# A change to a kernel

A Trainium2 kernel in Tile for eight cores. Each change is traced through the code before it is run; then its result is given, and at the end why.

## The inputs

From the reference program:

~~~python
kernel_name = 'mk_cond_seq_d1_seqx_r2_d9c5c8'
~~~

The reference program's inputs, by name, type and shape, before any split over the cores:

~~~text
x: bfloat16 [2, 2048, 512]
cond_1024: bfloat16 [2, 512]
L0_cond_Wc: bfloat16 [512, 3072]
L0_cond_bc: bfloat16 [3072]
L0_cond_Wq: bfloat16 [512, 512]
L0_cond_bq: bfloat16 [512]
L0_cond_Wk: bfloat16 [512, 512]
L0_cond_bk: bfloat16 [512]
L0_cond_Wv: bfloat16 [512, 512]
L0_cond_bv: bfloat16 [512]
L0_cond_Wo: bfloat16 [512, 512]
L0_cond_bo: bfloat16 [512]
L0_cond_W1: bfloat16 [512, 2048]
L0_cond_b1: bfloat16 [2048]
L0_cond_W2: bfloat16 [2048, 512]
L0_cond_b2: bfloat16 [512]
~~~

## The kernel

This version passes the check below.

~~~python
import contextlib
from concourse import bass, mybir
from concourse.libnrt import (
    TRN2_NUM_CORES_PER_NODE,
    PhysicalAddress,
    get_dma_mask_from_physical,
    logical_to_physical_core_id,
)
from concourse.kernels.custom_comms.operand import DstId, remote_transfer
BF = mybir.dt.bfloat16
F32 = mybir.dt.float32
ALU = mybir.AluOpType
AF = mybir.ActivationFunctionType
ET = mybir.EngineType
NODE = TRN2_NUM_CORES_PER_NODE
GROUPS = [list(range(8))]
S = 2048
H = 512
EPS = 1e-5
QB = 512
NQB = S // QB
NCH = 4
PSUM = bass.MemoryType.PSUM
def input_shard_spec():
    return {}
def _phys(arm, rank):
    node_id_4 = arm.node_id_4
    lg = arm.logical % NODE
    return logical_to_physical_core_id(lg - lg % 8 + rank, node_id_4 & 1, trn_type="TRN2")
def _pick(ps, pd, taken, n):
    free = get_dma_mask_from_physical(ps, pd) & ~taken
    mine = [e for e in range(16) if free >> e & 1][:n]
    assert len(mine) == n, (ps, pd, hex(free))
    return sum(1 << e for e in mine)
def kernel(tc, ins, outs):
    nc = tc.nc
    out = outs[0]
    ins = {k: v[(slice(None),) * len(v.shape)] for k, v in ins.items()}
    x = ins["x"].rearrange("b s f -> (b s) f")
    Wc, bc = ins["L0_cond_Wc"], ins["L0_cond_bc"]
    cond = ins["cond_1024"]
    Wq, Wk, Wv, Wo = (ins["L0_cond_W" + n] for n in "qkvo")
    bq, bk, bv, bo = (ins["L0_cond_b" + n] for n in "qkvo")
    W1, b1, W2, b2 = (ins["L0_cond_" + n] for n in ("W1", "b1", "W2", "b2"))
    pid = nc.sync.partition_id()
    bat = nc.sync.snap(pid // 4)
    grp = nc.sync.snap(pid % 4)
    es = contextlib.ExitStack()
    with es:
        es.enter_context(tc.manual_schedule(engines={ET.PE, ET.Activation, ET.SP, ET.DVE, ET.Pool}))
        cst = es.enter_context(tc.tile_pool(name="cst", bufs=1))
        sm = es.enter_context(tc.tile_pool(name="sm", bufs=6))
        pp = es.enter_context(tc.tile_pool(name="pp", bufs=6))
        yp = es.enter_context(tc.tile_pool(name="yp", bufs=2))
        ps_s = es.enter_context(tc.tile_pool(name="ps_s", bufs=3, space=PSUM))
        ps_a = es.enter_context(tc.tile_pool(name="ps_a", bufs=1, space=PSUM))
        ps_m = es.enter_context(tc.tile_pool(name="ps_m", bufs=1, space=PSUM))
        early = contextlib.ExitStack()
        def T(shape, dt, name):
            return cst.tile(shape, dt, name=name)
        def mm(o, l, r, a, z, **kw):
            nc.tensor.matmul(o, l, r, start=a, stop=z, **kw)
        def bank(shape, dt):
            return ps_m.tile(shape, dt, name="ps")
        kT = [T([128, 512], BF, f"kT{c}") for c in range(NCH)]
        kS = [T([128, 512], BF, f"kS{c}") for c in range(NCH)]
        qT = [T([128, 512], BF, f"qT{c}") for c in range(NCH)]
        qS = [T([128, 512], BF, f"qS{c}") for c in range(NCH)]
        va = [T([128, 4, 4, 33], BF, f"va{c}") for c in range(NCH)]
        xnT = [T([128, 4, 512], BF, f"xnT{c}") for c in range(NCH)]
        wcg = T([128, 4, 4 * H], BF, "wcg")
        wo = T([128, 4, H], BF, "wo")
        w1 = T([128, 4, 2048], BF, "w1")
        w2 = T([128, 16, H], BF, "w2")
        b1T = T([128, 16], BF, "b1T")
        bcT = T([128, 24], BF, "bcT")
        bcast = T([128, 4, H], BF, "bcast")
        xo = T([128, NQB, H], BF, "xo")
        gath = T([128, NQB, 8, H], BF, "gath")
        yall = T([128, NQB, 4, 128], BF, "yall")
        bqkv = T([128, 3], BF, "bqkv")
        wmk = T([128, 4, 192], BF, "wmk")
        wmq = T([128, 4, 192], BF, "wmq")
        wmv = T([128, 4, 128], BF, "wmv")
        cT = T([128, 4], BF, "cT")
        xs = early.enter_context(tc.tile_pool(name="xs", bufs=16))
        ea = early.enter_context(tc.tile_pool(name="ea", bufs=1))
        xw = early.enter_context(tc.tile_pool(name="xw", bufs=4))
        wca = ea.tile([128, 4, 1024], BF, name="wca")
        wqkv = [ea.tile([128, 4, 128], BF, name=f"w{n}") for n in "qkv"]
        Wcv = Wc.rearrange("(k p) n -> p k n", p=128)
        bcv = bc.rearrange("(j p) -> p j", p=128)
        nc.scalar.dma_start(out=wca[:, :, 0:512], in_=Wcv[:, :, 0:512])
        tiny = T([128, 1], F32, "tiny")
        nc.vector.memset(tiny[:], 0.0)
        nc.scalar.activation(tiny[:], tiny[:], AF.Exp)
        nc.scalar.dma_start(out=wca[:, :, 512:1024], in_=Wcv[:, :, 512:1024])
        xt = {}
        def load_x(t):
            xt[t] = xs.tile([128, H], BF, name="xx")
            nc.sync.dma_start(out=xt[t][:], in_=x[bass.ds(bat * S + t * 128, 128), :])
        def load_w(i, W):
            nc.sync.dma_start(out=wqkv[i][:], in_=W.rearrange("(k p) n -> p k n", p=128)[:, :, bass.ds(grp * 128, 128)])
        load_x(0)
        nc.sync.dma_start(out=cT[:], in_=cond[bass.ds(bat, 1), :].rearrange("o (k p) -> p (o k)", p=128))
        for t in range(1, 4):
            load_x(t)
        nc.sync.dma_start(out=bcT[:, 0:8], in_=bcv[:, 0:8])
        load_w(1, Wk)
        load_w(0, Wq)
        for i, bb in ((1, bk), (0, bq), (2, bv)):
            nc.sync.dma_start(out=bqkv[:, i:i + 1], in_=bb[bass.ds(grp * 128, 128)].unsqueeze(1))
        load_x(4)
        load_x(5)
        load_w(2, Wv)
        for t in range(6, 16):
            load_x(t)
        ident = T([128, 128], BF, "ident")
        nc.gpsimd.memset(ident[:], 0.0)
        nc.gpsimd.affine_select(out=ident[:], in_=ident[:], compare_op=ALU.not_equal, fill=1.0,
                                base=0, pattern=[[-1, 128]], channel_multiplier=1)
        mhalf = T([128, 4], F32, "mhalf")
        nc.gpsimd.memset(mhalf[:], -0.5)
        for c in range(NCH):
            nc.gpsimd.memset(va[c][:, :, :, 32:33], 1.0)
        warm = T([128, 512], BF, "warm")
        def warmup(n):
            ps = bank([128, 512], F32)
            for _ in range(n):
                mm(ps[:], warm[:, 0:128], warm[:], True, True)
        c6T = T([128, 24], F32, "c6T")
        def cond_cols(j0, j1, w, wo_):
            ps = bank([128, 512], F32)
            for j in range(j0, j1):
                for k in range(4):
                    mm(ps[:, j - j0:j - j0 + 1], w[:, k, j * 128 - wo_:(j + 1) * 128 - wo_], sT[:, k:k + 1], k == 0, k == 3)
            nc.vector.tensor_add(c6T[:, j0:j1], ps[:, 0:j1 - j0], bcT[:, j0:j1])
        def stats(src, mv):
            st = sm.tile([128, 6], F32, name="st")
            nc.vector.bn_stats(st[:], src)
            nc.vector.bn_aggr(mv, st[:])
        def rstd(mv, rs, n):
            ve = sm.tile([128, 4], F32, name="ve")
            nc.vector.tensor_scalar_add(ve[:, 0:n], mv, EPS)
            nc.gpsimd.tensor_tensor(rs, ve[:, 0:n], mhalf[:, 0:n], op=ALU.pow)
        xnt = {}
        lnp = {}
        def ln_stats(p):
            mv = sm.tile([128, 4, 2], F32, name="mv")
            rs = sm.tile([128, 4], F32, name="rs")
            for i in range(2):
                stats(xt[2 * p + i][:], mv[:, i])
            rstd(mv[:, 0:2, 1], rs[:, 0:2], 2)
            lnp[p] = mv, rs
        def ln_norm(p, e1):
            mv, rs = lnp[p]
            for i, eng in ((0, nc.vector), (1, e1)):
                xnt[2 * p + i] = xw.tile([128, H], BF, name="xn")
                eng.tensor_scalar(xnt[2 * p + i][:], xt[2 * p + i][:], mv[:, i, 0:1], rs[:, i:i + 1],
                                  op0=ALU.subtract, op1=ALU.mult)
        def transposes(pt, t0):
            for i in range(2):
                for k in range(4):
                    nc.tensor.transpose(pt[:, k, i * 128:(i + 1) * 128], xnt[t0 + i][:, k * 128:(k + 1) * 128], ident[:])
        nc.vector.memset(warm[:], 0.0)
        warmup(16)
        mv0 = sm.tile([128, 4, 2], F32, name="mv")
        rs0 = sm.tile([128, 4], F32, name="rs")
        lnp[0] = mv0, rs0
        stats(xt[0][:], mv0[:, 0])
        stats(xt[1][:], mv0[:, 1])
        rstd(mv0[:, 0:2, 1], rs0[:, 0:2], 2)
        ec = T([128, 4], F32, "ec")
        nc.scalar.activation(ec[:], cT[:], AF.Exp, scale=-1.0)
        nc.vector.tensor_scalar_add(ec[:], ec[:], 1.0)
        rc = T([128, 4], F32, "rc")
        nc.vector.reciprocal(rc[:], ec[:])
        sT = T([128, 4], BF, "sT")
        nc.vector.tensor_mul(sT[:], rc[:], cT[:])
        stats(xt[2][:], mv0[:, 2])
        ln_norm(0, nc.vector)
        stats(xt[3][:], mv0[:, 3])
        rstd(mv0[:, 2:4, 1], rs0[:, 2:4], 2)
        lnp[1] = mv0[:, 2:4], rs0[:, 2:4]
        pt0 = ps_s.tile([128, 2, 4, 256], BF, name="sp")
        transposes(pt0[:, 0], 0)
        nc.scalar.activation(xnT[0][:, :, 0:256], pt0[:, 0], AF.Copy)
        cond_cols(0, 8, wca, 0)
        sc1 = T([128, 4], F32, "sc1")
        nc.vector.tensor_scalar_add(sc1[:], c6T[:, 4:8], 1.0)
        shb = T([128, 4], BF, "shb")
        nc.vector.tensor_copy(shb[:], c6T[:, 0:4])
        ln_norm(1, nc.vector)
        transposes(pt0[:, 1], 2)
        warmup(3)
        psb = bank([128, 512], F32)
        for i in (1, 0, 2):
            for k in range(4):
                mm(psb[:, i:i + 1], wqkv[i][:, k], shb[:, k:k + 1], k == 0, k == 3)
        cqkv = T([128, 3], F32, "cqkv")
        for k in range(4):
            nc.scalar.activation(wmq[:, k, 0:128], wqkv[0][:, k], AF.Copy, scale=sc1[:, k:k + 1])
        for k in range(4):
            nc.vector.tensor_scalar_mul(wmk[:, k, 0:128], wqkv[1][:, k], sc1[:, k:k + 1])
        nc.vector.tensor_copy(xnT[0][:, :, 256:512], pt0[:, 1])
        nc.vector.tensor_add(cqkv[:], psb[:, 0:3], bqkv[:])
        for k in range(4):
            nc.gpsimd.tensor_scalar_mul(wmv[:, k], wqkv[2][:, k], sc1[:, k:k + 1])
        def proj(ps, w, o, c):
            for k in range(4):
                mm(ps, w[:, k, o:o + 128], xnT[c][:, k], k == 0, k == 3)
        warmup(3)
        pkq = ps_s.tile([128, 2, 512], F32, name="sp")
        proj(pkq[:, 0], wmk, 0, 0)
        proj(pkq[:, 1], wmq, 0, 0)
        ln_stats(2)
        nc.vector.tensor_scalar_add(kT[0][:], pkq[:, 0], cqkv[:, 1:2])
        nc.scalar.activation(qT[0][:], pkq[:, 1], AF.Identity, bias=cqkv[:, 0:1])
        nc.gpsimd.tensor_copy(wmq[:, :, 128:192], wmq[:, :, 0:64])
        nc.vector.tensor_copy(wmk[:, :, 128:192], wmk[:, :, 0:64])
        ln_norm(2, nc.vector)
        ln_stats(3)
        def v_proj(c):
            ps = bank([128, 4, 128], F32)
            for t in range(4):
                for k in range(4):
                    mm(ps[:, t], xnT[c][:, k, t * 128:(t + 1) * 128], wmv[:, k], k == 0, k == 3)
            nc.vector.tensor_copy(va[c][:, :, :, 0:32], ps[:].rearrange("p t (h d) -> p t h d", h=4))
        def chunk_T(c, h):
            pt = bank([128, 4, 256], BF)
            transposes(pt, c * 4 + 2 * h)
            nc.vector.tensor_copy(xnT[c][:, :, h * 256:(h + 1) * 256], pt[:])
        def dup(dst, src):
            nc.sync.dma_start(out=dst[64:128, :], in_=src[0:64, :])
            nc.sync.dma_start(out=dst[0:64, :], in_=src[64:128, :])
        def chunk_K(c):
            ps = bank([128, 512], F32)
            proj(ps[:], wmk, 0, c)
            nc.vector.tensor_scalar_add(kT[c][:], ps[:], cqkv[:, 1:2])
            dup(kS[c], kT[c])
        def chunk_Q(c):
            ps = bank([128, 512], F32)
            proj(ps[:], wmq, 0, c)
            nc.vector.tensor_scalar_add(qT[c][:], ps[:], cqkv[:, 0:1])
            dup(qS[c], qT[c])
        seq = [(0, pr, 4 * c + 2 * d, c == 0 and d == 0, d == 1, c) for c in range(4) for pr in range(2) for d in range(2)]
        seq += [(q, pr, 2 * d, d == 0, d == 7, None) for q in range(1, NQB) for pr in range(2) for d in range(8)]
        seq = [(q, pr, kt, kt == 0 or (c is not None and kt % 4 == 0), last, c) for q, pr, kt, _, last, c in seq]
        NIT = len(seq)
        slots = {}
        ptl = {}
        accs = {}
        accS = [T([128, 4, 2, 33], F32, f"accS{p}") for p in range(2)]
        ys = {}
        def qk(j):
            q, pr, kt, _, _, _ = seq[j]
            a = ps_s.tile([128, 2, 512], F32, name="sp")
            b = yield_slot = None
            slots[j] = [a, None]
            return a
        def qk_mm(tile_, q, pr, kt, odd, plain):
            own = (pr == 0) != odd or plain
            if plain:
                base = pr * 64
            else:
                base = 64 if odd else 0
            k_, q_ = (kT, qT) if own else (kS, qS)
            for h in range(2):
                r = base + h * 32
                mm(tile_[:, h], k_[kt // 4][r:r + 32, (kt % 4) * 128:(kt % 4 + 1) * 128], q_[q][r:r + 32, :], True, True,
                   tile_position=(r, 0))
        def emit_qk(j):
            q, pr, kt, _, _, _ = seq[j]
            plain = j == 0
            a = ps_s.tile([128, 2, 512], F32, name="sp")
            b = ps_s.tile([128, 2, 512], F32, name="sp")
            qk_mm(a, q, pr, kt, False, plain)
            qk_mm(b, q, pr, kt + 1, True, plain)
            slots[j] = [a, b]
        def emit_exp(j, i):
            p = pp.tile([128, 2, 512], BF, name="p")
            nc.scalar.activation(p[:], slots[j][i][:], AF.Exp, scale=1.0 / 32.0)
            ptl[j, i] = p
        def emit_pv(j):
            q, pr, kt0, first, last, c = seq[j]
            if first:
                accs[0] = ps_a.tile([128, 4, 2, 33], F32, name="acc")
            acc = accs[0]
            for i in range(2):
                kt = kt0 + i
                p = ptl.pop((j, i))
                for h in range(2):
                    for s in range(4):
                        mm(acc[:, s, h], p[:, h, s * 128:(s + 1) * 128], va[kt // 4][:, kt % 4, pr * 2 + h],
                           first and i == 0 and h == 0 and s == 0, last and i == 1, skip_group_check=True)
            if not last:
                return
            if q not in ys:
                ys[q] = yp.tile([128, 4, 4, 32], BF, name="y")
            y = ys[q]
            src = acc
            if c is not None:
                if c == 0:
                    nc.vector.tensor_copy(accS[pr][:], acc[:])
                else:
                    nc.vector.tensor_add(accS[pr][:], acc[:], accS[pr][:])
                if c < 3:
                    return
                src = accS[pr]
            rl = sm.tile([128, 4, 2, 1], F32, name="rl")
            nc.vector.reciprocal(rl[:], src[:, :, :, 32:33])
            nc.vector.tensor_mul(y[:, :, pr * 2:pr * 2 + 2], src[:, :, :, 0:32], rl[:].broadcast_to([128, 4, 2, 32]))
        st = {}
        def y_T(q):
            pt = bank([128, 4, 128], BF)
            for s in range(4):
                nc.tensor.transpose(pt[:, s], ys[q][:, s].rearrange("p h d -> p (h d)"), ident[:])
            yT = yp.tile([128, 4, 128], BF, name="yT")
            nc.vector.tensor_scalar_add(yT[:], pt[:], cqkv[:, 2:3])
            exchange(q, yT)
        def exchange(q, yT):
            tcc = st["cc"]
            arr = tcc.sems[q]
            for arm in tc.SwitchCoreId([ET.Pool], n=4 * NODE):
                rank = arm.logical % 8
                me = arm.pa.phys
                taken = 0
                trs = []
                for s in range(4):
                    pd = _phys(arm, rank // 4 * 4 + s)
                    m = _pick(me, pd, taken, 4)
                    taken |= m
                    pa = PhysicalAddress.from_phys(pd)
                    trs.append(remote_transfer(dst_ids=[DstId(rid=arm.pa.rid, pnc=pa.pnc)], dma_engine_mask=m,
                                               remote_sem=arr.sem, src=yT[:, s], dst=yall[:, q, rank % 4]))
                tcc.remote_dma_fused(trs)
            tcc.wait_inc(arr, 16, acquire=[yall[:, q]])
        def gather(q, ot):
            tcc = st["cc"]
            arr = tcc.sems[4 + q]
            for arm in tc.SwitchCoreId([ET.Pool], n=4 * NODE):
                rank = arm.logical % 8
                pd = _phys(arm, 0)
                m = _pick(arm.pa.phys, pd, 0, 8)
                pa = PhysicalAddress.from_phys(pd)
                tcc.remote_dma_fused([remote_transfer(dst_ids=[DstId(rid=arm.pa.rid, pnc=pa.pnc)], dma_engine_mask=m,
                                                      remote_sem=arr.sem, src=ot[:], dst=gath[:, q, rank])])
                if rank == 0 and q == NQB - 1:
                    tcc.wait_inc(arr, 64, acquire=[gath[:, q]])
            if q == NQB - 1:
                store(q)
        def gather_wait(q):
            for arm in tc.SwitchCoreId([ET.Pool], n=4 * NODE):
                if arm.logical % 8 == 0:
                    st["cc"].wait_inc(st["cc"].sems[4 + q], 64, acquire=[gath[:, q]])
            store(q)
        def store(q):
            for b in range(2):
                nc.sync.dma_start(out=out[b, q * QB:(q + 1) * QB, :].rearrange("(s p) f -> p s f", p=128),
                                  in_=gath[:, q, b * 4:b * 4 + 4])
        def mlp(q):
            d = {}
            wk = st["wk"]
            def wo_mm():
                ps = bank([128, 512], F32)
                for g in range(4):
                    mm(ps[:], yall[:, q, g], wo[:, g], g == 0, g == 3)
                x1 = d["x1"] = wk.tile([128, H], F32, name="x1")
                nc.vector.tensor_add(x1[:], ps[:], xo[:, q])
                mv = sm.tile([128, 4, 2], F32, name="mv")
                rs = sm.tile([128, 4], F32, name="rs")
                stats(x1[:], mv[:, 0])
                rstd(mv[:, 0:1, 1], rs[:, 0:1], 1)
                xn = d["xn"] = wk.tile([128, H], BF, name="xn2")
                nc.vector.tensor_scalar(xn[:], x1[:], mv[:, 0, 0:1], rs[:, 0:1], op0=ALU.subtract, op1=ALU.mult)
                nc.vector.tensor_add(x1[:], x1[:], gbias[:, 1])
            def tr():
                xn = d["xn"]
                pt = bank([128, 4, 128], BF)
                for k in range(4):
                    nc.tensor.transpose(pt[:, k], xn[:, k * 128:(k + 1) * 128], ident[:])
                xm = d["xm"] = wk.tile([128, 4, 128], BF, name="xm")
                for k in range(4):
                    nc.vector.tensor_scalar(xm[:, k], pt[:, k], st["sc2"][:, k:k + 1], c6T[:, 12 + k:13 + k],
                                            op0=ALU.mult, op1=ALU.add)
                d["hb"] = wk.tile([128, 16, 128], F32, name="hb")
            def w1_mm(m4, ph=None):
                ph = bank([128, 4, 128], F32) if ph is None else ph.rearrange("p (m t) -> p m t", m=4)
                for mmi in range(4):
                    m = m4 * 4 + mmi
                    for k in range(4):
                        mm(ph[:, mmi], w1[:, k, m * 128:(m + 1) * 128], d["xm"][:, k], k == 0, k == 3)
                nc.vector.tensor_tensor(d["hb"][:, m4 * 4:m4 * 4 + 4], ph[:],
                                        b1T[:, m4 * 4:m4 * 4 + 4].unsqueeze(2).broadcast_to([128, 4, 128]), op=ALU.add)
            def gelu(a, z):
                if "hT" not in d:
                    d["hT"] = wk.tile([128, 16, 128], BF, name="hT")
                nc.scalar.activation(d["hT"][:, a:z], d["hb"][:, a:z], AF.Gelu)
            def w2_mm(i, n):
                if i == 0:
                    d["po"] = bank([128, 512], F32)
                for m in range(16 * i // n, 16 * (i + 1) // n):
                    mm(d["po"][:], d["hT"][:, m], w2[:, m], m == 0, m == 15)
                if i == n - 1:
                    ot = wk.tile([128, H], BF, name="ot")
                    nc.vector.tensor_add(ot[:], d["po"][:], d["x1"][:])
                    gather(q, ot)
            return wo_mm, tr, w1_mm, gelu, w2_mm
        wl = {}
        def load_gates(i):
            if i == 0:
                for a in range(2):
                    nc.sync.dma_start(out=wcg[:, :, a * 1024:(a + 1) * 1024], in_=Wcv[:, :, 1024 + a * 1024:2048 + a * 1024])
                nc.sync.dma_start(out=bcT[:, 8:24], in_=bcv[:, 8:24])
                for i_, src in enumerate((bc[1024:1536], bc[2560:3072], bo, b2)):
                    nc.sync.dma_start(out=bcast[:, i_], in_=src.unsqueeze(0).broadcast_to([128, H]))
            else:
                nc.sync.dma_start(out=wo[:], in_=Wo.rearrange("(k p) n -> p k n", p=128))
                for a in range(2):
                    nc.sync.dma_start(out=w1[:, :, a * 1024:(a + 1) * 1024],
                                      in_=W1.rearrange("(k p) n -> p k n", p=128)[:, :, a * 1024:(a + 1) * 1024])
                for a in range(2):
                    nc.sync.dma_start(out=w2[:, a * 8:a * 8 + 8],
                                      in_=W2.rearrange("(k p) n -> p k n", p=128)[:, a * 8:a * 8 + 8])
                nc.sync.dma_start(out=b1T[:], in_=b1.rearrange("(j p) -> p j", p=128))
                for q in range(NQB):
                    nc.sync.dma_start(out=xo[:, q], in_=x[bass.ds(bat * S + q * QB + grp * 128, 128), :])
        gb = T([128, 2, H], BF, "gb")
        gbias = T([128, 2, H], BF, "gbias")
        sTb = T([128, 4, 128], BF, "sTb")
        nc.gpsimd.tensor_copy(sTb[:], sT[:].unsqueeze(2).broadcast_to([128, 4, 128]))
        def cond2():
            cond_cols(12, 20, wcg, 1024)
            sc2 = st["sc2"] = T([128, 4], F32, "sc2")
            nc.vector.tensor_scalar_add(sc2[:], c6T[:, 16:20], 1.0)
        def gate(i):
            c0 = (0, 1536)[i]
            ps = bank([128, 512], F32)
            for k in range(4):
                mm(ps[:], sTb[:, k], wcg[:, k, c0:c0 + H], k == 0, k == 3)
            nc.vector.tensor_add(gb[:, i], ps[:], bcast[:, i])
            nc.vector.tensor_mul(gbias[:, i], gb[:, i], bcast[:, 2 + i])
            if i == 0:
                for k in range(4):
                    nc.vector.tensor_mul(wo[:, k], wo[:, k], gb[:, 0])
                for q in range(NQB):
                    nc.vector.tensor_add(xo[:, q], xo[:, q], gbias[:, 0])
            else:
                for k in range(16):
                    nc.gpsimd.tensor_mul(w2[:, k], w2[:, k], gb[:, 1])
        forced = {}
        def at(it, fn, *a):
            forced.setdefault(it, []).append((fn, a))
        for c in range(1, NCH):
            b0 = 4 * (c - 1)
            at(b0, chunk_K, c)
            at(b0 + 1, v_proj, c)
            if c < 3:
                at(b0 + 2, chunk_T, c + 1, 0)
                at(b0 + 3, chunk_T, c + 1, 1)
        pend = []
        def bg(start, gap, cost, fn, *a):
            pend.append((start, gap, cost, fn, a))
        bg(8, 1, 0.6, cond2)
        bg(10, 1, 1.05, chunk_Q, 1)
        bg(11, 1, 1.05, gate, 0)
        bg(12, 1, 1.05, gate, 1)
        bg(13, 1, 1.05, chunk_Q, 2)
        bg(14, 1, 1.05, chunk_Q, 3)
        bg(17, 1, 0.3, y_T, 0)
        def open_late():
            early.close()
            st["wk"] = es.enter_context(tc.tile_pool(name="wk", bufs=2))
            st["cc"] = es.enter_context(tc.collective(replica_groups=GROUPS, shared_outs=[yall[:], gath[:]], sems=2 * NQB))
        ms = {}
        def add_mlp(q, start):
            def first():
                ms[q] = mlp(q)
                ms[q][0]()
            bg(start, 1, 1.05, first)
            bg(0, 3, 0.3, lambda: ms[q][1]())
            for m4 in range(4):
                bg(0, 2 if m4 == 0 else 1, 1.05, lambda m4=m4: ms[q][2](m4))
            if m4 == 3:
                bg(0, 1, 0.0, lambda: ms[q][3](0, 16))
                for i in range(4):
                    bg(0, 2 if i == 0 else 1, 1.05, lambda i=i: ms[q][4](i, 4))
        add_mlp(0, 21)
        bg(33, 1, 0.3, y_T, 1)
        add_mlp(1, 37)
        bg(49, 1, 0.3, y_T, 2)
        bg(0, 1, 0, gather_wait, 0)
        add_mlp(2, 53)
        at(60, gather_wait, 1)
        emit_qk(0)
        psw = ps_s.tile([128, 2, 512], F32, name="sp")
        proj(psw[:, 0], wmk, 64, 0)
        proj(psw[:, 1], wmq, 64, 0)
        swb = T([128, 2], F32, "swb")
        nc.sync.dma_start(out=swb[64:128, :], in_=cqkv[0:64, 0:2])
        nc.sync.dma_start(out=swb[0:64, :], in_=cqkv[64:128, 0:2])
        nc.vector.tensor_scalar_add(kS[0][:], psw[:, 0], swb[:, 1:2])
        nc.vector.tensor_scalar_add(qS[0][:], psw[:, 1], swb[:, 0:1])
        v_proj(0)
        ln_norm(3, nc.vector)
        chunk_T(1, 0)
        chunk_T(1, 1)
        ln_stats(4)
        after = {0: [(ln_norm, 4), (ln_stats, 5)], 1: [(ln_norm, 5)], 3: [(ln_stats, 6)], 4: [(ln_norm, 6), (ln_stats, 7)],
                 5: [(ln_norm, 7)]}
        def zero_gath(i):
            nc.gpsimd.memset(gath[:, i // 8, i % 8], 0.0)
        last_it = -10
        spent = 0.0
        for j in range(NIT + 1):
            if j < NIT:
                emit_exp(j, 0)
            if j + 1 < NIT:
                emit_qk(j + 1)
            if j < NIT:
                emit_exp(j, 1)
            if j >= 1:
                emit_pv(j - 1)
            for fn, a in forced.get(j, ()):
                fn(*a)
            for fn, p in after.get(j, ()):
                if fn is ln_norm:
                    fn(p, nc.gpsimd)
                else:
                    fn(p)
            if j == 4:
                load_gates(0)
            if j == 9:
                load_gates(1)
            if 7 <= j < 15:
                for i in range(4 * (j - 7), 4 * (j - 7) + 4):
                    zero_gath(i)
            if j == 15:
                open_late()
            spent = max(spent - 0.85, -0.9)
            while pend and j >= pend[0][0] and j - last_it >= pend[0][1] and spent < 0.3:
                _, _, cost, fn, a = pend.pop(0)
                fn(*a)
                last_it = j
                spent += cost
        y_T(3)
        for _, _, _, fn, a in pend:
            fn(*a)
        warmup(6)
        wo_mm, tr, w1_mm, gelu, w2_mm = mlp(3)
        wo_mm()
        gather_wait(2)
        warmup(10)
        tr()
        warmup(2)
        for m4 in range(4):
            w1_mm(m4, ps_s.tile([128, 2, 512], F32, name="sp")[:, 0])
        for m4 in range(4):
            gelu(m4 * 4, m4 * 4 + 4)
        w2_mm(0, 1)
~~~

## The check

Each version is built for the chip and then run in the instruction-level simulator with its race detector on. The run must end, and the outputs must be finite and agree with the reference within bounds. A version can fail by a data race, a semaphore race, a deadlock, NaN or inf, wrong values, a read of memory that it has not written, or a refusal by the build. The simulator fills memory that was never written with NaN and refuses most reads of bytes that still belong to an earlier tile. Tile gives a tile its slot at its first write; tiles of one tag take their slots in the order in which the code first writes them, while other ready work may be reordered; a deadlock over slots is found when the kernel is built.

## Change 1, to the kernel above

~~~diff
--- before.py
+++ after.py
@@ -79,8 +79,8 @@
         gath = T([128, NQB, 8, H], BF, "gath")
         yall = T([128, NQB, 4, 128], BF, "yall")
         bqkv = T([128, 3], BF, "bqkv")
-        wmk = T([128, 4, 192], BF, "wmk")
-        wmq = T([128, 4, 192], BF, "wmq")
+        wmk = T([128, 4, 128], BF, "wmk")
+        wmq = T([128, 4, 128], BF, "wmq")
         wmv = T([128, 4, 128], BF, "wmv")
         cT = T([128, 4], BF, "cT")
         xs = early.enter_context(tc.tile_pool(name="xs", bufs=16))
@@ -94,7 +94,6 @@
         tiny = T([128, 1], F32, "tiny")
         nc.vector.memset(tiny[:], 0.0)
         nc.scalar.activation(tiny[:], tiny[:], AF.Exp)
-        nc.scalar.dma_start(out=wca[:, :, 512:1024], in_=Wcv[:, :, 512:1024])
         xt = {}
         def load_x(t):
             xt[t] = xs.tile([128, H], BF, name="xx")
@@ -105,6 +104,7 @@
         nc.sync.dma_start(out=cT[:], in_=cond[bass.ds(bat, 1), :].rearrange("o (k p) -> p (o k)", p=128))
         for t in range(1, 4):
             load_x(t)
+        nc.sync.dma_start(out=wca[:, :, 512:1024], in_=Wcv[:, :, 512:1024])
         nc.sync.dma_start(out=bcT[:, 0:8], in_=bcv[:, 0:8])
         load_w(1, Wk)
         load_w(0, Wq)
@@ -124,8 +124,9 @@
         for c in range(NCH):
             nc.gpsimd.memset(va[c][:, :, :, 32:33], 1.0)
         warm = T([128, 512], BF, "warm")
+        wps = [ps_a.tile([128, 512], F32, name="acc")]
         def warmup(n):
-            ps = bank([128, 512], F32)
+            ps = wps[0]
             for _ in range(n):
                 mm(ps[:], warm[:, 0:128], warm[:], True, True)
         c6T = T([128, 24], F32, "c6T")
@@ -185,14 +186,15 @@
         pt0 = ps_s.tile([128, 2, 4, 256], BF, name="sp")
         transposes(pt0[:, 0], 0)
         nc.scalar.activation(xnT[0][:, :, 0:256], pt0[:, 0], AF.Copy)
+        warmup(4)
         cond_cols(0, 8, wca, 0)
         sc1 = T([128, 4], F32, "sc1")
         nc.vector.tensor_scalar_add(sc1[:], c6T[:, 4:8], 1.0)
         shb = T([128, 4], BF, "shb")
         nc.vector.tensor_copy(shb[:], c6T[:, 0:4])
         ln_norm(1, nc.vector)
+        warmup(2)
         transposes(pt0[:, 1], 2)
-        warmup(3)
         psb = bank([128, 512], F32)
         for i in (1, 0, 2):
             for k in range(4):
@@ -209,15 +211,13 @@
         def proj(ps, w, o, c):
             for k in range(4):
                 mm(ps, w[:, k, o:o + 128], xnT[c][:, k], k == 0, k == 3)
-        warmup(3)
+        warmup(4)
         pkq = ps_s.tile([128, 2, 512], F32, name="sp")
         proj(pkq[:, 0], wmk, 0, 0)
         proj(pkq[:, 1], wmq, 0, 0)
         ln_stats(2)
         nc.vector.tensor_scalar_add(kT[0][:], pkq[:, 0], cqkv[:, 1:2])
         nc.scalar.activation(qT[0][:], pkq[:, 1], AF.Identity, bias=cqkv[:, 0:1])
-        nc.gpsimd.tensor_copy(wmq[:, :, 128:192], wmq[:, :, 0:64])
-        nc.vector.tensor_copy(wmk[:, :, 128:192], wmk[:, :, 0:64])
         ln_norm(2, nc.vector)
         ln_stats(3)
         def v_proj(c):
@@ -238,6 +238,7 @@
             proj(ps[:], wmk, 0, c)
             nc.vector.tensor_scalar_add(kT[c][:], ps[:], cqkv[:, 1:2])
             dup(kS[c], kT[c])
+            load_gates(c)
         def chunk_Q(c):
             ps = bank([128, 512], F32)
             proj(ps[:], wmq, 0, c)
@@ -271,7 +272,7 @@
                    tile_position=(r, 0))
         def emit_qk(j):
             q, pr, kt, _, _, _ = seq[j]
-            plain = j == 0
+            plain = j < 4
             a = ps_s.tile([128, 2, 512], F32, name="sp")
             b = ps_s.tile([128, 2, 512], F32, name="sp")
             qk_mm(a, q, pr, kt, False, plain)
@@ -312,7 +313,10 @@
             nc.vector.tensor_mul(y[:, :, pr * 2:pr * 2 + 2], src[:, :, :, 0:32], rl[:].broadcast_to([128, 4, 2, 32]))
         st = {}
         def y_T(q):
-            pt = bank([128, 4, 128], BF)
+            if q == NQB - 1:
+                pt = ps_s.tile([128, 2, 8, 128], BF, name="sp")[:, 0, 0:4]
+            else:
+                pt = bank([128, 4, 128], BF)
             for s in range(4):
                 nc.tensor.transpose(pt[:, s], ys[q][:, s].rearrange("p h d -> p (h d)"), ident[:])
             yT = yp.tile([128, 4, 128], BF, name="yT")
@@ -371,6 +375,9 @@
                 rs = sm.tile([128, 4], F32, name="rs")
                 stats(x1[:], mv[:, 0])
                 rstd(mv[:, 0:1, 1], rs[:, 0:1], 1)
+                d["mv"] = mv, rs
+            def norm2():
+                x1, (mv, rs) = d["x1"], d["mv"]
                 xn = d["xn"] = wk.tile([128, H], BF, name="xn2")
                 nc.vector.tensor_scalar(xn[:], x1[:], mv[:, 0, 0:1], rs[:, 0:1], op0=ALU.subtract, op1=ALU.mult)
                 nc.vector.tensor_add(x1[:], x1[:], gbias[:, 1])
@@ -405,26 +412,28 @@
                     ot = wk.tile([128, H], BF, name="ot")
                     nc.vector.tensor_add(ot[:], d["po"][:], d["x1"][:])
                     gather(q, ot)
-            return wo_mm, tr, w1_mm, gelu, w2_mm
+            return wo_mm, tr, w1_mm, gelu, w2_mm, norm2
         wl = {}
+        W1v = W1.rearrange("(k p) n -> p k n", p=128)
+        W2v = W2.rearrange("(k p) n -> p k n", p=128)
         def load_gates(i):
             if i == 0:
-                for a in range(2):
-                    nc.sync.dma_start(out=wcg[:, :, a * 1024:(a + 1) * 1024], in_=Wcv[:, :, 1024 + a * 1024:2048 + a * 1024])
+                nc.sync.dma_start(out=wcg[:, :, 0:1024], in_=Wcv[:, :, 1024:2048])
+            elif i == 1:
+                nc.sync.dma_start(out=wcg[:, :, 1024:2048], in_=Wcv[:, :, 2048:3072])
                 nc.sync.dma_start(out=bcT[:, 8:24], in_=bcv[:, 8:24])
                 for i_, src in enumerate((bc[1024:1536], bc[2560:3072], bo, b2)):
                     nc.sync.dma_start(out=bcast[:, i_], in_=src.unsqueeze(0).broadcast_to([128, H]))
+            elif i == 2:
+                nc.sync.dma_start(out=wo[:], in_=Wo.rearrange("(k p) n -> p k n", p=128))
+                nc.sync.dma_start(out=w1[:, :, 0:1024], in_=W1v[:, :, 0:1024])
             else:
-                nc.sync.dma_start(out=wo[:], in_=Wo.rearrange("(k p) n -> p k n", p=128))
-                for a in range(2):
-                    nc.sync.dma_start(out=w1[:, :, a * 1024:(a + 1) * 1024],
-                                      in_=W1.rearrange("(k p) n -> p k n", p=128)[:, :, a * 1024:(a + 1) * 1024])
-                for a in range(2):
-                    nc.sync.dma_start(out=w2[:, a * 8:a * 8 + 8],
-                                      in_=W2.rearrange("(k p) n -> p k n", p=128)[:, a * 8:a * 8 + 8])
-                nc.sync.dma_start(out=b1T[:], in_=b1.rearrange("(j p) -> p j", p=128))
                 for q in range(NQB):
                     nc.sync.dma_start(out=xo[:, q], in_=x[bass.ds(bat * S + q * QB + grp * 128, 128), :])
+                nc.sync.dma_start(out=b1T[:], in_=b1.rearrange("(j p) -> p j", p=128))
+                nc.sync.dma_start(out=w1[:, :, 1024:2048], in_=W1v[:, :, 1024:2048])
+                for a in range(2):
+                    nc.sync.dma_start(out=w2[:, a * 8:a * 8 + 8], in_=W2v[:, a * 8:a * 8 + 8])
         gb = T([128, 2, H], BF, "gb")
         gbias = T([128, 2, H], BF, "gbias")
         sTb = T([128, 4, 128], BF, "sTb")
@@ -446,18 +455,27 @@
                 for q in range(NQB):
                     nc.vector.tensor_add(xo[:, q], xo[:, q], gbias[:, 0])
             else:
-                for k in range(16):
-                    nc.gpsimd.tensor_mul(w2[:, k], w2[:, k], gb[:, 1])
+                pass
+        def scale_w2(a):
+            for k in range(4 * a, 4 * a + 4):
+                nc.vector.tensor_mul(w2[:, k], w2[:, k], gb[:, 1])
         forced = {}
         def at(it, fn, *a):
             forced.setdefault(it, []).append((fn, a))
-        for c in range(1, NCH):
-            b0 = 4 * (c - 1)
-            at(b0, chunk_K, c)
-            at(b0 + 1, v_proj, c)
-            if c < 3:
-                at(b0 + 2, chunk_T, c + 1, 0)
-                at(b0 + 3, chunk_T, c + 1, 1)
+        at(0, v_proj, 0)
+        at(0, chunk_T, 1, 0)
+        at(0, ln_norm, 3, nc.vector)
+        at(0, chunk_T, 1, 1)
+        at(1, chunk_K, 1)
+        at(2, v_proj, 1)
+        at(2, chunk_T, 2, 0)
+        at(3, chunk_T, 2, 1)
+        at(4, chunk_K, 2)
+        at(5, v_proj, 2)
+        at(6, chunk_T, 3, 0)
+        at(7, chunk_T, 3, 1)
+        at(8, chunk_K, 3)
+        at(9, v_proj, 3)
         pend = []
         def bg(start, gap, cost, fn, *a):
             pend.append((start, gap, cost, fn, a))
@@ -468,6 +486,8 @@
         bg(13, 1, 1.05, chunk_Q, 2)
         bg(14, 1, 1.05, chunk_Q, 3)
         bg(17, 1, 0.3, y_T, 0)
+        for a in range(4):
+            bg(18, 1, 0.0, scale_w2, a)
         def open_late():
             early.close()
             st["wk"] = es.enter_context(tc.tile_pool(name="wk", bufs=2))
@@ -478,7 +498,8 @@
                 ms[q] = mlp(q)
                 ms[q][0]()
             bg(start, 1, 1.05, first)
-            bg(0, 3, 0.3, lambda: ms[q][1]())
+            bg(0, 1, 0.0, lambda: ms[q][5]())
+            bg(0, 1, 0.3, lambda: ms[q][1]())
             for m4 in range(4):
                 bg(0, 2 if m4 == 0 else 1, 1.05, lambda m4=m4: ms[q][2](m4))
             if m4 == 3:
@@ -493,21 +514,11 @@
         add_mlp(2, 53)
         at(60, gather_wait, 1)
         emit_qk(0)
-        psw = ps_s.tile([128, 2, 512], F32, name="sp")
-        proj(psw[:, 0], wmk, 64, 0)
-        proj(psw[:, 1], wmq, 64, 0)
-        swb = T([128, 2], F32, "swb")
-        nc.sync.dma_start(out=swb[64:128, :], in_=cqkv[0:64, 0:2])
-        nc.sync.dma_start(out=swb[0:64, :], in_=cqkv[64:128, 0:2])
-        nc.vector.tensor_scalar_add(kS[0][:], psw[:, 0], swb[:, 1:2])
-        nc.vector.tensor_scalar_add(qS[0][:], psw[:, 1], swb[:, 0:1])
-        v_proj(0)
-        ln_norm(3, nc.vector)
-        chunk_T(1, 0)
-        chunk_T(1, 1)
-        ln_stats(4)
-        after = {0: [(ln_norm, 4), (ln_stats, 5)], 1: [(ln_norm, 5)], 3: [(ln_stats, 6)], 4: [(ln_norm, 6), (ln_stats, 7)],
-                 5: [(ln_norm, 7)]}
+        dup(kS[0], kT[0])
+        dup(qS[0], qT[0])
+        load_gates(0)
+        after = {0: [(ln_stats, 4)], 1: [(ln_norm, 4), (ln_stats, 5)], 2: [(ln_norm, 5)],
+                 3: [(ln_stats, 6)], 4: [(ln_norm, 6), (ln_stats, 7)], 5: [(ln_norm, 7)]}
         def zero_gath(i):
             nc.gpsimd.memset(gath[:, i // 8, i % 8], 0.0)
         last_it = -10
@@ -528,10 +539,6 @@
                     fn(p, nc.gpsimd)
                 else:
                     fn(p)
-            if j == 4:
-                load_gates(0)
-            if j == 9:
-                load_gates(1)
             if 7 <= j < 15:
                 for i in range(4 * (j - 7), 4 * (j - 7) + 4):
                     zero_gath(i)
@@ -546,9 +553,11 @@
         y_T(3)
         for _, _, _, fn, a in pend:
             fn(*a)
+        wps[0] = ps_a.tile([128, 512], F32, name="acc")
         warmup(6)
-        wo_mm, tr, w1_mm, gelu, w2_mm = mlp(3)
+        wo_mm, tr, w1_mm, gelu, w2_mm, norm2 = mlp(3)
         wo_mm()
+        norm2()
         gather_wait(2)
         warmup(10)
         tr()
~~~

### Trace

1. The hunks in order.
- `wmk` and `wmq` shrink from 192 to 128 columns.
- The second `wca` DMA moves from the scalar queue to the sync queue.
- `warmup` writes `wps[0]`, a `ps_a` tile of tag `acc`, instead of a `ps_m` bank. Warmup counts and places change.
- The column copies 128:192 are removed.
- `chunk_K` calls `load_gates(c)`, and `plain` becomes `j < 4`.
- `y_T(3)` takes an `sp` tile.
- `norm2` is split from `wo_mm`.
- `load_gates` has four parts, and the w2 scaling moves to `scale_w2` on vector.
- `forced`, `after` and `pend` are rearranged.
- `psw` and `swb` give way to `dup(kS[0], kT[0])` and `dup(qS[0], qT[0])`.
- A second `acc` warmup tile appears at the end.

2. `wmk` and `wmq` columns. Does anything still read past 128? The readers are `proj(..., wmk, 0, ...)` and the same for `wmq`. The two calls with offset 64 left with `psw`, so 128 columns suffice. SBUF in `cst` only shrinks, since `swb` goes too.

3. `wca` second half. Its reader is `cond_cols(0, 8, wca, 0)`, traced after the sync DMA, so Tile makes it wait. The DMA is a plain HBM to SBUF copy and legal on sync.

4. Warmup tile. PSUM is 3 `sp` slots of 4096 bytes (6 banks), plus one `acc` and one `ps` bank, making 8. `[128, 512]` F32 is 2048 bytes, exactly a bank, so the `acc` slot stays one bank. Tiles are grouped by `name`, as `cst` with bufs=1 already relies on. The last early access is `warmup(4)` before `pkq`. The next `acc` tile is first written in `emit_pv(0)` at j=1, later on PE. No later call touches the old tile, because `wps[0]` is replaced before `warmup(6)`. The final `acc` tile waits only for the vector reads of `emit_pv(63)`, already traced.

5. Do leftover written-bits disturb the accumulator? Warmups leave all 512 columns set. The first PV matmul has start true (`first and i == 0 and h == 0 and s == 0`). The Trainium skill's PSUM page says such a matmul clears the bits over the whole bank for the quadrants it writes, here all 128 partitions. The other seven column groups then overwrite first and accumulate afterwards, so the values are right.

6. `plain` for j=0..3. The entries are (0,0,0), (0,0,2), (0,1,0), (0,1,2) as (q, pr, kt). All use `kT[0]` and `qT[0]`. With pr=1 the base is 64, so r=64 and 96 hold heads 2 and 3, matching `va[..., pr * 2 + h]`. Can different row tiles meet in one bank, which Tile would not guard on PE? The two h values write `tile_[:, 0]` and `tile_[:, 1]`, separate 2 KiB banks, and `a` and `b` are separate tiles. A reused slot first waits for its exp. That closes it.

7. `kS[0]` and `qS[0]`. `dup` copies partitions 0:64 to 64:128 and back, which is what the swapped projection produced. The first reader of `qS[0]` is `emit_qk(4)`, called at j=3, after the pre-loop `dup`. `kS[0]` is first read with q=1. Tile tracks both DMA writes.

8. Early schedule, first trips.
- j=0: `v_proj(0)`, then `chunk_T(1, 0)` reads `xnt[4]`, `xnt[5]` from the pre-loop `ln_norm(2)`. `ln_norm(3)` uses `lnp[3]` and writes `xnt[6]`, `xnt[7]`, then `chunk_T(1, 1)` reads them.
- `emit_pv(0)` runs at j=1, after `va[0]`.
- j=1: `chunk_K(1)` has all of `xnT[1]`; then `ln_norm(4)`, whose stats came at j=0.
- j=2: `chunk_T(2, 0)` reads tiles 8 and 9; then `ln_norm(5)`.
- j=3: `chunk_T(2, 1)` reads 10 and 11.
- j=4 and 5: `ln_norm(6)` and `ln_norm(7)`; j=6 and 7 read 12 to 15.

9. `xw` slots, bufs=4. Tiles 8 and 9 replace 4 and 5, read at j=0. Tiles 10 and 11 replace 6 and 7, read at j=0. Tiles 12 and 13 replace 8 and 9, read at j=2; 14 and 15 replace 10 and 11, read at j=3. Each reader stands earlier in the code than the new write, so no cycle exists. The `mv` tag takes seven tiles up to `ln_stats(7)`, which reuses `mv0`, long consumed.

10. K and V deadlines. `emit_qk(4)` at j=3 needs `chunk_K(1)` at 1; `emit_qk(8)` at j=7 needs `chunk_K(2)` at 4; `emit_qk(12)` at j=11 needs `chunk_K(3)` at 8. `emit_pv(4)`, `(8)`, `(12)` run at 5, 9, 13, and their `v_proj` calls stand at 2, 5, 9. At j=9 `emit_pv(8)` precedes `v_proj(3)` but needs only `va[2]`.

11. `sp` slots without `psw`: pt0 s0, pkq s1, a0 s2, b0 s0, a1 s1, b1 s2. b1 needs `emit_exp(0, 0)`, which is traced before `emit_qk(1)` on another engine. a2 takes s0 after `emit_exp(0, 1)`. No cycle.

12. `load_gates` runs 0 before the loop, 1 at j=1, 2 at j=4, 3 at j=8. `cond2` reads wcg columns 512:1536 and bcT at j=8, written by parts 0 and 1. `gate(0)` at 11 reads `wo` (part 2), `xo` (part 3) and `bcast` (part 1). In part 3, `w2` loads before `scale_w2` at 18 to 21. `gb[:, 1]` comes from `gate(1)` at 12. The name `load_gates` is bound before the first `chunk_K` call. Could the sync queue wait on itself? Its `dup` waits depend on projections fed by x and weight loads issued earlier, so no.

13. `pend` by hand. cond2 8, Q1 10, gates 11 and 12, Q2 13, Q3 14 (before `emit_qk(16)` at 15), y_T(0) 17 after `open_late`, w2 scaling 18 to 21. mlp(0): first 22, norm2 23, tr 24, w1 26 to 29, gelu 30, w2 32 to 35. y_T(1) is at 36, mlp(1) runs from 37 with w2 at 47 to 50, y_T(2) 51, gather_wait(0) 52. mlp(2): first 53, w1 57 to 60, gelu 61, w2 at 63 and 64, two pieces left over.

14. That leaves `d["po"]` holding the only `ps` bank while `y_T(3)` runs. Would that deadlock PE? It would with `bank`, but `if q == NQB - 1:` takes an `sp` tile. `[128, 2, 8, 128]` BF is 4096 bytes, and `[:, 0, 0:4]` is 1024 bytes in one bank, with the shape `pt[:, s]` expects. No other `ps` write stands before the rest of `w2_mm`, because `warmup(6)` now uses `acc`. Closed.

15. `norm2` reads `mv` and `rs` kept in `d["mv"]`, and no other `mv` tile intervenes. It updates `x1` before `w2_mm` reads it, and index 5 and the six-way unpack match. `scale_w2` multiplies SBUF bf16 operands all starting at partition 0.

16. Collectives. `exchange(3)` still precedes `gather(2)` on Pool, and each wait has its own semaphore after its gather. `early` closes at j=15; its last reader is `chunk_T(3, 1)` at j=7. No early tile is touched later.

17. Nothing fails in the trace. The riskiest new access is `y_T(3)` while the `ps` bank is open, closed by its `ps_s.tile`. Next is the shared `acc` slot, closed by the start flag and by PE order. The forecast is a pass.

Verdict before the run: it passes the check (chance of passing: 90 in 100).

### Result

The version passed the check.

## Why change 1 passed

A near version deadlocked:

~~~text
concourse.bass_interp.DeadlockException: Deadlock detected!
Tile ps_5592 (needed by I-5593, InstMatmult from kernel.py::318) is waiting for a slot of tag 'ps' (without tag= or offset=, a tile's tag is its name) of pool 'ps_m' (bufs=1); all of that tag's slots are held by ps_5564.
If the tiles on a line above must be live at the same time, raise bufs= for their tag or give some of them another tag.
Core 0, ins I-5594, InstMatmult from kernel.py::318 deadlocked waiting for instruction I-5593, InstMatmult from kernel.py::318 to start in instruction I-5594
[cut]
~~~

From that version to this one:

~~~diff
--- before.py
+++ after.py
@@ -314,5 +314,8 @@
         st = {}
         def y_T(q):
-            pt = bank([128, 4, 128], BF)
+            if q == NQB - 1:
+                pt = ps_s.tile([128, 2, 8, 128], BF, name="sp")[:, 0, 0:4]
+            else:
+                pt = bank([128, 4, 128], BF)
             for s in range(4):
                 nc.tensor.transpose(pt[:, s], ys[q][:, s].rearrange("p h d -> p (h d)"), ident[:])
~~~

The place most likely to break is `y_T(3)`. Recounting `pend` with NIT = 64, the last background MLP runs `w2_mm(0, 4)` at j = 63 and `w2_mm(1, 4)` at j = 64. Two quarters are left for the final `for _, _, _, fn, a in pend`, after `y_T(3)`. At that call `d["po"] = bank([128, 512], F32)` still holds the only `ps` slot.

In the near version `y_T(3)` took its tile from `bank`. Its transposes waited for that slot, while the matmuls and the vector add that free it stood later in the code, and `tc.manual_schedule` with `ET.PE` among its engines keeps PE's instructions in the order of the code. The message says this: `ps_5592` waits, all slots held by `ps_5564`, which is `po`, since no `bank` call stands between its opening at j = 63 and `y_T(3)`. It is a refusal while building, so no program reaches a chip.

The line `if q == NQB - 1:` takes an `sp` tile instead. Its three slots are freed by the exps, all traced earlier.

In the starting kernel the plain `bank` was safe through timing: gap 3 before `tr` put `first` at 54, `tr` at 57, the w1 steps at 59 to 62 and gelu at 63. `w2_mm(0, 4)` could come at 65 earliest, so `po` opened after `y_T(3)`. The deciding rule, one slot per `bufs=1` tag until its last user, comes from the message and the code.

The trace in hindsight. The forecast was right, and step 14 decided it on counts from step 13 that recount correctly. Step 14 has one false reason: "because `warmup(6)` now uses `acc`". `warmup(6)` stands after the loop over the remaining `pend`, so it never precedes the rest of `w2_mm`; the conclusion holds because only `w2_mm` pieces remain there. The near run confirms the deadlock that step 14 said `bank` would give, and the pass settles its doubt about the `sp` tile, the shared `acc` slot of steps 4 and 5, and the `sp` rotation of step 11, as far as the checker goes. No step rested on left-out lines.

To carry over. When a change shortens gaps in a background schedule, recount which single-slot PSUM tile is open when the loop ends, and check that each call placed before the leftover work takes its tile from another tag.
